# A change to a kernel

A Trainium2 kernel in Tile. Each change is traced through the code before it is run; then its result is given, and at the end why.

## The inputs

From the reference program:

~~~python
kernel_name = 'mk_flamingo_gated_d4_seqx_r8_0dbdb7'
~~~

The reference program's inputs, by name, type and shape:

~~~text
x: float32 [2, 256, 256]
ctx_2048: float32 [2, 512, 256]
mask_BxS2_bk0: bool [2, 512]
g_xattn: float32 [4]
g_ffn: float32 [4]
L0_ffn_W_up: float32 [1024, 256]
L0_ffn_W_gate: float32 [1024, 256]
L0_ffn_W_down: float32 [256, 1024]
L1_xattn_Wq: float32 [256, 2048]
L1_xattn_Wk: float32 [256, 2048]
L1_xattn_Wv: float32 [256, 2048]
L1_xattn_Wo: float32 [2048, 256]
L1_ffn_w_gate_up: float32 [2048, 256]
L1_ffn_w_down: float32 [256, 1024]
L2_xattn_Wq: float32 [256, 256]
L2_xattn_Wg: float32 [256, 256]
L2_xattn_bg: float32 [256]
L2_xattn_Wkv: float32 [512, 256]
L2_xattn_Wo: float32 [256, 256]
L2_ffn_router_w: float32 [256, 8]
L2_ffn_gate_w: float32 [8, 256, 512]
L2_ffn_up_w: float32 [8, 256, 512]
L2_ffn_down_w: float32 [8, 512, 256]
L3_ffn_router: float32 [256, 8]
L3_ffn_w_up_gate: float32 [8, 256, 352]
L3_ffn_w_down: float32 [8, 176, 256]
L3_ffn_shared_w_up_gate: float32 [256, 1408]
L3_ffn_shared_w_down: float32 [704, 256]
~~~

## The kernel

This version passes the check below. Parts that the changes do not touch are left out, as marked.

~~~python
from collections import deque
from contextlib import ExitStack
from functools import partial
import concourse.bass as bass
import concourse.tile as tile
from concourse import mybir
from concourse.masks import make_identity
from concourse._compat import with_exitstack
F32 = mybir.dt.float32
F32R = mybir.dt.float32r
I32 = mybir.dt.int32
U8 = mybir.dt.uint8
# ... lines 13 to 15 left out
P = 128
NT = 4
D = 256
T = NT * P
B = 2
M = 512
# ... lines 22 to 29 left out
EPS = 2.0 ** -12
# ... lines 31 to 38 left out
def flamingo(ctx: ExitStack, tc: tile.TileContext, a: dict, out: bass.AP):
    nc = tc.nc
    def pool(name, bufs, space=None):
        kw = {} if space is None else {"space": space}
# ... lines 43 to 45 left out
    q2 = pool("q2", Q2)
    q1 = pool("q1", 4)
    small = pool("small", 6)
    ps_acc = pool("ps_acc", 2, bass.MemoryType.PSUM)
    x = const.tile([P, NT, D], F32, name="x")
    nat = pool("nat", 1)
    ctx_nat = nat.tile([P, B, 2, 2 * D], F32, tag="nat", name="ctx_nat")
    turned_ctx = pool("turned_ctx", 1)
    ctxT = turned_ctx.tile([P, B, 2, M], F32, tag="ctxT", name="ctxT")
    graw = const.tile([P, 8], F32, name="graw")
    def load_context(queue, tile, b):
        if tile is not ctxT:
            queue.dma_start(tile[:, b], a["ctx"][b * M : (b + 1) * M, :].rearrange("(h p r) d -> p h (r d)", p=P, r=2))
        else:
            queue.dma_start(ctxT[:, b],
                            a["ctxT"][:, b * M : (b + 1) * M].rearrange("(k p) m -> p k m", p=P))
# ... lines 62 to 65 left out
    load_context(nc.sync, ctxT, 0)
    nc.scalar.dma_start(graw[:, 0:4], a["g_xattn"].partition_broadcast(P))
    nc.scalar.dma_start(graw[:, 4:8], a["g_ffn"].partition_broadcast(P))
    slab = pool("slab", 1)
    def pair(i, name, dtype=F32):
        return slab.tile([P, 2, WCOLS], dtype, tag=f"p{i}", name=name)
# ... lines 72 to 75 left out
    def load_group(g):
        w = pair((0, 1, 2, 0)[g], "w1").rearrange("p s c -> p (s c)")
# ... lines 78 to 80 left out
    w0 = pair(5, "w0")
# ... lines 82 to 84 left out
    load_context(nc.sync, ctxT, 1)
    w0_q = pair(2, "w0_q")
    l0_w.append(load(w0_q[:, 0, :], "l0_down"))
    l1_w = [load_group(0), load_group(1)]
    mask_words = const.tile([P, 2], I32, name="mask_words")
# ... lines 90 to 105 left out
    busy = ps_acc.tile([P, P], F32, tag="acc", name="busy")
    for _ in range(WARM):
        nc.tensor.matmul(busy, lhsT=ones, rhs=ones, start=True, stop=True)
    before = const.tile([P, P], F32R, name="before")
    nc.gpsimd.affine_select(out=before, in_=ones, compare_op=ALU.is_gt, fill=0.0, base=0,
# ... lines 111 to 139 left out
    def behind(i, j, reason):
        tc.add_manual_dep(i.ins, j.ins.name, mybir.DependencyInfo(
            mybir.DependencyClass.NoSync, mybir.DependencyReason.DATA), reason=reason)
    turn = [0]
    def evict(dst, src):
        turn[0] ^= 1
        if turn[0]:
            nc.vector.tensor_copy(dst, src)
        else:
            nc.scalar.copy(dst, src)
    pending = deque()
    def later(fn, lag=2):
        pending.append(fn)
# ... lines 153 to 157 left out
    line, pool_line, pe_line = [], [], []
    def inline(i, line=line):
        if line:
            if line[-1] is not None:
                behind(i, line[-1], "in the order of the text")
            line[:] = [i]
# ... lines 164 to 175 left out
    def norm_tiles(take, xn=None):
        ready = 0 if xn is None else NT
        if xn is None:
            xn = q4.tile([P, NT, D], F32, tag="q4", name="xn")
        for n in range(NT):
# ... lines 181 to 183 left out
            for k in range(2):
                inline(nc.tensor.transpose(tr[:, k, :], xn[:, n, k * P : (k + 1) * P], ident), pe_line)
# ... lines 186 to 189 left out
    def batch(t, k, ts=slice(0, T)):
        return t[:, ts.start // 256 : ts.stop // 256, k, :]
    def normed_T(keep=False):
        xT = q4.tile([P, B, 2, 256], F32, tag="q4", name="xT")
        xn = norm_tiles(lambda n, tr: nc.scalar.copy(tokens(xT, n), tr))
# ... lines 195 to 201 left out
    def mm(shape=None):
        return ps_mm.tile(shape or [P, 512], F32, tag="mm", name="mm")
    def chain(dst, pairs):
        for i, (lhsT, rhs) in enumerate(pairs):
            inline(nc.tensor.matmul(dst, lhsT=lhsT, rhs=rhs, start=(i == 0), stop=(i == len(pairs) - 1)), pe_line)
    def add_to_x(n, acc, scalar, cols=slice(0, D)):
        return inline(nc.vector.scalar_tensor_tensor(x[:, n, cols], acc, scalar, x[:, n, cols], ALU.mult, ALU.add))
    def softmax_rows(scores, total):
        nmax = small.tile([P, 1], F32, tag="nmax", name="nmax")
        nc.vector.reduce_max(nmax, scores, axis=AX.X, negate=True)
        pr = q2.tile([P, M], F32, tag="q2", name="prob")
# ... lines 213 to 215 left out
    def load_table(fn, last, why):
        t = small.tile([P, 1], F32, tag="warm", name="warm", bufs=1)
        behind(nc.scalar.activation(t, eps_ln, fn), last, why)
    def hidden(xT, chunks, act_w, lin_w, hT, both_w=None, pause=lambda ci, b: False):
        ps = {}
        for ci, (off, sz), ts in by_batch(chunks):
            if sz == 64:
                p = mm()
                chain(p, [(both_w(k), batch(xT, k)) for k in range(2)])
                s = q2.tile([P, T], F32, tag="q2", name="silu")
# ... lines 226 to 228 left out
            if ci not in ps:
                ps[ci] = mm(), mm()
            pa, pb = ps[ci]
            for w, p in ((act_w, pa), (lin_w, pb)):
                chain(p[:sz, ts], [(w(k, off, sz), batch(xT, k, ts)) for k in range(2)])
            if ts.stop == T:
                s = q2.tile([P, T], F32, tag="q2", name="silu")
                silus[:] = [nc.scalar.activation(s[:sz, :], pa[:sz, :], AF.Silu)]
                nc.vector.tensor_mul(hT[ci // 2][:sz, ci % 2, :], s[:sz, :], pb[:sz, :])
            if pause(ci, ts.stop // T):
# ... lines 239 to 241 left out
    def down(hT, chunks, w, scalar, tiles=range(NT)):
        for n in tiles:
            acc = ps_acc.tile([P, D], F32, tag="acc", name="acc")
            chain(acc, [(hT[ci // 2][hidden_rows(sz), ci % 2, n * P : (n + 1) * P], w(ci, hidden_rows(sz)))
                        for ci, (_, sz) in enumerate(chunks)])
            add_to_x(n, acc, scalar(n))
    signs, scales, bounds, parts = [], [], [], []
    def ternary_sum(w):
        part = small.tile([P, 1], F32, tag="tq", name="tq_part")
        inline(nc.vector.tensor_reduce(part, w, AX.X, ALU.add, apply_absolute_value=True))
        parts.append(part)
    def ternary_total(tot, w):
        return nc.tensor.matmul(tot, lhsT=ones, rhs=parts[w], start=True, stop=True)
    def ternary_scale(tot):
# ... lines 256 to 259 left out
        scales.append(sc[:, 0:1])
        bounds.append(sc)
    below = deque()
    def ternary_below(w):
        for i in range(2):
# ... lines 265 to 267 left out
            below.append((wi, sc, t))
    def ternary_signs():
        for _ in range(2):
            wi, sc, t = below.popleft()
            signs.append(q4.tile([P, 1024], F32R, tag="q4", name="signs"))
            inline(nc.vector.scalar_tensor_tensor(signs[-1], wi, sc[:, 1:2], t, ALU.is_gt, ALU.subtract))
    def halves(hi, lo, v):
        top = q2.tile([P, T], F32, tag="q2", name="top")
        nc.vector.tensor_scalar(top.bitcast(I32), v.bitcast(I32), -4096, None, ALU.bitwise_and)
        nc.scalar.copy(hi, top)
# ... lines 278 to 284 left out
    vo = pair(3, "vo").rearrange("p s (x h i c) -> p s x h i c", x=4, i=2, c=32)
    ctxT_rows = ctxT.rearrange("p b k (i r) -> p b k i r", r=2)
    line.append(None)
# ... lines 288 to 301 left out
    for n in range(2):
# ... lines 303 to 308 left out
        stats.append((mv[:, 0:1], rstd))
# ... lines 310 to 312 left out
    pool_line.append(last_const)
    load_table(AF.Exp, root, "one table after the other")
# ... lines 315 to 323 left out
    def in_turn(i):
        if pe_last:
            behind(i, pe_last[-1], "in turn, as each change of tiling drains the array")
        pe_last[:] = [i]
    def l0_scores(n, i, half):
        b, hf = n // 2, n % 2
        ps = [ps_l0.tile([P, 2, D], F32, tag="s0", name="s0") for _ in range(4)]
# ... lines 331 to 336 left out
        es = [q2.tile([P, 2, D], F32, tag="q2", name="e0") for _ in range(4)]
        for j in range(4):
            exps.append(nc.scalar.activation(es[j], ps[j], AF.Exp))
# ... lines 340 to 354 left out
    def l0_exchange(mixed, scale=False, end=False):
        p = ps_acc.tile([P, 2, D], F32, tag="acc", name="den") if end else ps_l0.tile([P, 2, D], F32, tag="s0", name="den")
# ... lines 357 to 361 left out
    def l0_finish(n, den, mixed):
        r = q1.tile([P, D], F32, tag="q1", name="r0")
        inline(nc.vector.reciprocal(r, den))
        sums.append(mixed[:, 1, :])
# ... lines 366 to 369 left out
    mixed, acc, es, stats, sums = {}, {}, {}, {}, []
    for s in range(18):
        n = s // 4
        if s < 16:
            es[s] = l0_scores(n, s // 2 % 2, s % 2)
        if 1 <= s <= 16:
            m, i, half = (s - 1) // 4, (s - 1) // 2 % 2, (s - 1) % 2
            if half == 0:
                acc[m, i] = ps_acc.tile([P, D], F32, tag="acc", name="acc")
            l0_values(m, i, half, es.pop(s - 1), acc[m, i])
        if s == 0:
            ternary_sum(l0_w[0])
            ternary_sum(l0_w[1])
        if s == 3:
            behind(nc.scalar.activation(tg, graw, AF.Tanh), exps[-5], "with the table of exponentials")
            p = ps_l0.tile([P, 2, D], F32, tag="s0", name="tot")
            for w in range(2):
                in_turn(ternary_total(p[:, w, 0:1], w))
            for w in range(2):
                ternary_scale(p[:, w, 0:1])
            ternary_below(0)
            value_columns(1)
            queries([2, 3], rest)
        if s % 4 == 2 and s < 16:
            mixed[n] = q2.tile([P, 2, D], F32, tag="q2", name="mixed")
            l0_join(0, acc[n, 0], mixed[n])
            if n == 0:
                rest = [norm_stats(m) for m in (2, 3)]
            else:
                ternary_signs()
        if s % 4 == 0 and s:
            l0_join(1, acc[n - 1, 1], mixed[n - 1])
            if n > 1:
                norm_apply(n - 2, xn0, stats[n - 2])
        if s % 4 == 1 and s > 1:
            den = l0_exchange(mixed[n - 1], n == 2, n == 4)
            r = l0_finish(n - 1, den, mixed[n - 1])
            stats[n - 1] = norm_stats(n - 1)
            if n == 1:
                ternary_sum(l0_w[2])
            if n < 3:
                ternary_below(n)
# ... lines 412 to 418 stand in the diff
    ps_mm = pool("ps_mm", 4, bass.MemoryType.PSUM)
    ps_tr = pool("ps_tr", 2, bass.MemoryType.PSUM)
# ... lines 421 to 446 stand in the diff
        nc.gpsimd.tensor_sub(dst[1], src, t)
        nc.vector.scalar_tensor_tensor(dst[2], dst[1].bitcast(F32), -1.0 / EPS, t, ALU.mult, ALU.add)
    def three(same, cross, left, right):
        for k in range(2):
            for i in range(2):
                inline(nc.tensor.matmul(same, lhsT=left(i, k), rhs=right(i, k), start=(k == 0 and i == 0), stop=(k == 1 and i == 1)), pe_line)
        for k in range(2):
            inline(nc.tensor.matmul(cross, lhsT=left(2, k), rhs=right(2, k), start=(k == 0), stop=(k == 1)), pe_line)
    def joined(dst, same, cross, scale=1.0):
        nc.scalar.mul(dst, cross, -EPS * scale)
        return inline(nc.vector.scalar_tensor_tensor(dst, same, (1.0 + EPS) * scale, dst, ALU.mult, ALU.add))
    def parted(dst, left, right):
        same, cross = mm(), mm()
        three(same, cross, left, right)
        joined(dst, same, cross)
    def head_parts(h, i, w=None):
        if w is None:
            w = q4.tile([P, 3, 2, HD], F32R, tag="q4", name="h_parts")
        t = q2.tile([P, 2, HD], F32, tag="q2", name="h_top")
        weight_parts([w[:, j] for j in range(3)], l1_w[h // 4][i][:, :, (h % 4) * HD : (h % 4 + 1) * HD], t)
        return w
    def wide_parts(w, src, k):
        t = q2.tile([P, 512], F32, tag="q2", name="w_top")
        weight_parts([x[:, k, :] for x in w], src[:, k, :], t)
    def value_tiles():
        return [q4.tile([P, 2, 512], F32R, tag="q4", name="v_parts") for _ in range(3)]
    def keys_half(kT, w, b):
        parted(kT[:, b * M : (b + 1) * M], lambda i, k: w[:, i, k, :], lambda i, k: ctx_parts[i][:, b, k, :])
    def context_tile(mt):
        return lambda i, k: ctx_parts[i][:, mt // 4, k, mt % 4 * P : (mt % 4 + 1) * P]
    def values_tile(v, w, mt):
        parted(v[:, mt, :], context_tile(mt), lambda i, k: w[i][:, k, :])
    def transposed(pr, dst, view=None):
        tr = ps_tr.tile([P, 4, P], F32, tag="tr", name="tr")
        for c in range(4):
            inline(nc.tensor.transpose(tr[:, c, :], pr[:, c * P : (c + 1) * P] if view is None else view(pr, c), ident), pe_line)
        evict(dst, tr)
    def dense_ffn(layer, xT, act, lin, dn, pause):
        aw = act.rearrange("p (k e) -> p k e", k=2)
        lw = lin.rearrange("p (k e) -> p k e", k=2)
        dw = dn.rearrange("p (c d) -> p c d", d=D)
        hT = [q4.tile([P, 2, T], F32, tag="q4", name="hT") for _ in range(4)]
        for _ in hidden(xT, FCH, lambda k, o, s: aw[:, k, o : o + s], lambda k, o, s: lw[:, k, o : o + s], hT, pause=pause):
            pass
        down(hT, FCH, lambda c, s: dw[:, c, :], lambda n: gf(layer))
    def ternary_ffn():
        xs = [q4.tile([P, B, 2, 256], F32R, tag="q4", name="xs") for _ in range(2)]
        def split(n, tr):
            top = q1.tile([P, 2, P], F32, tag="q1", name="topx")
# ... lines 496 to 502 stand in the diff
                inline(nc.tensor.transpose(tr[:, k, :], xn0[:, n, k * P : (k + 1) * P], ident), pe_line)
# ... lines 504 to 514 stand in the diff
                for i in range(2):
                    nc.tensor.matmul(outs[dh], lhsT=w[:, dh * P : (dh + 1) * P], rhs=h[:, i, :],
                                     start=(c == 0 and i == 0), stop=(c == 7 and i == 1))
# ... lines 518 to 534 stand in the diff
                nc.vector.tensor_mul(s, s, ps[c][1])
                h = q4.tile([P, 2, T], F32R, tag="q4", name="hT")
                halves(h[:, 0, :], h[:, 1, :], s)
                later(lambda c=c, h=h: l0_down(c, h), 1)
        flush()
        for dh in range(2):
            p = outs[dh]
            o = q2.tile([P, T], F32, tag="q2", name="o0")
            nc.scalar.copy(o, p)
            tr = ps_tr.tile([P, NT, P], F32, tag="tr", name="tr")
            for n in range(NT):
# ... lines 546 to 551 stand in the diff
        p = mm()
# ... lines 553 to 559 stand in the diff
        whole_keys(0, b)
    xT = q4.tile([P, B, 2, 256], F32, tag="q4", name="xT")
    def turned_x(n, tr):
        nc.scalar.copy(tokens(xT, n), tr)
        if n == 1:
            whole_keys(1, 0)
    norm_tiles(turned_x)
    whole_keys(1, 1)
    def l1_scores(b, qT, kT):
        cols = slice(b * 256, (b + 1) * 256)
        es = []
        for half in range(2):
            s = mm([P, 2, D])
            for k in range(2):
                c = b * M + (2 * half + k) * P
                chain(s[:, k, :], [(kT[:, c : c + P], qT[:, cols])])
            e = q2.tile([P, 2, D], F32, tag="q2", name="e1")
            nc.scalar.activation(e, s, AF.Exp)
            es.append(e)
        t = q2.tile([P, 2, D], F32, tag="q2", name="t1")
        nc.vector.tensor_add(t, es[0], es[1])
        total = q1.tile([P, D], F32, tag="q1", name="total1")
        nc.vector.tensor_add(total, t[:, 0, :], t[:, 1, :])
        return es, total
    def l1_attend(b, hl, v, es, oT):
        acc = ps_acc.tile([P, D], F32, tag="acc", name="acc")
        chain(acc, [(v[:, b * 4 + c, hl * HD : (hl + 1) * HD], es[c // 2][:, c % 2, :]) for c in range(4)])
        nc.scalar.copy(oT[:, b * 256 : (b + 1) * 256], acc)
    def l1_sums(totals):
        den = ps_acc.tile([P, D], F32, tag="acc", name="den1")
        for j, t in enumerate(totals):
            inline(nc.tensor.matmul(den[32 * j : 32 * j + 32, :], lhsT=ones[:, 0:32], rhs=t, start=True, stop=True), pe_line)
        d = q2.tile([P, D], F32, tag="q2", name="d1")
        rows = 32 * len(totals)
        nc.scalar.copy(d[0:rows, :], den[0:rows, :])
        return d
    def l1_scales(sums, part):
        r, g = (small.tile(list(sums.shape), F32, tag=f"{nm}{sums.shape[2]}", name=nm, bufs=2) for nm in ("rsum", "gsum"))
        inline(nc.vector.reciprocal(r, sums))
        inline(nc.vector.tensor_scalar_mul(g, r, gx(1)))
        for t, v in ((all_t, sums), (all_r, r)):
            nc.gpsimd.tensor_add(t[:, 0:part], t[:, 0:part], v.rearrange("p i j -> p (i j)"))
        return g
    def l1_turned(d, groups=4):
        tr = ps_acc.tile([P, 2, P], F32, tag="acc", name="tr1")
        rows = 32 * groups
        for i in range(2):
            inline(nc.tensor.transpose(tr[:, i, 0:rows], d[0:rows, i * P : (i + 1) * P], ident[0:rows, 0:rows]), pe_line)
        sums = small.tile([P, 2, groups], F32, tag=f"sum{groups}", name="sum1", bufs=2)
        nc.scalar.copy(sums, tr[:, :, 0:rows:32])
        return l1_scales(sums, 2 * groups)
    def l1_out(h, oT, tiles=range(NT), tile=lambda: ps_acc.tile([P, 2, D], F32, tag="acc", name="acc")):
# ... lines 612 to 617 left out
        def add(g, n, j=None):
            j = 2 * (h % 2) + n // 2 if j is None else j
# ... lines 620 to 622 left out
    def l1_done(h):
        if h == 3:
            l1_w.append(load_group(3))
        if h == 7:
            w = pair(1, "ffn1")
            ffn1.extend([load(w[:, 0, :], "l1_gate"), load(w[:, 1, :], "l1_up")])
        if h == 11:
            w = pair(2, "ffn1_l2")
            ffn1.extend([load(w[:, 0, :], "l1_down"), load(w[:, 1, :], "l2_attn")])
# ... lines 632 to 636 left out
    def query(h):
        qT = q2.tile([P, T], F32, tag="q2", name="qT")
# ... lines 639 to 643 left out
        same, cross = (ps_tr.tile([P, T], F32, tag="tr", name="q1") for _ in range(2))
# ... lines 645 to 649 left out
    held = w_values = q_next = None
# ... lines 651 to 653 left out
    def parts_of_x(b):
        src = xT[:, b].rearrange("p k t -> p (k t)")
        hi, rest, diff = (t[:, b].rearrange("p k t -> p (k t)") for t in x_parts)
        top, low = (q2.tile([P, 512], F32, tag="q2", name=nm) for nm in ("x_top", "x_low"))
        cut(top, src)
        nc.scalar.copy(hi, top)
        nc.gpsimd.tensor_sub(low, src, top)
        nc.scalar.mul(rest, low, 1.0 / EPS)
        nc.vector.tensor_sub(diff, top, rest.bitcast(F32))
    for h in range(16):
        g, hl = h // 4, h % 4
        v = v_next if hl == 0 else v
        kT = keys.pop(h)
        oTs[h] = q2.tile([P, T], F32, tag="q2", name="oT")
        if hl == 0 and g < 3:
            v_next = l1_values_tile(g + 1)
        ahead = h + 1 in w_keys
        if ahead:
            keys[h + 1] = q4.tile([P, B * M], F32, tag="q4", name="kT")
        for b in range(B):
# ... lines 674 to 689 left out
            if h == 0:
                if b == 0:
                    x_two = turned_ctx.tile([P, 2, B, 2, 256], F32R, tag="ctxT", name="x_two")
# ... lines 693 to 707 left out
            if hl and g < 3:
                n = 2 * (hl - 1) + b
                for mt in ([n], [4, 5], [6, 7])[max(0, n - 3)]:
                    values_tile(v_next, w_values, mt)
        qT = q_next
    for t in (line, pool_line):
        t.append(None)
    on_tr = lambda: ps_tr.tile([P, 2, D], F32, tag="tr", name="wo1")
    on_mm = partial(mm, [P, 2, D])
# ... lines 717 to 721 left out
    den = ps_acc.tile([P, 2, 1], F32, tag="acc", name="den1")
# ... lines 723 to 732 left out
    nc.scalar.copy(sums, den)
# ... lines 734 to 741 left out
    ctx_nat = nat.tile([P, B, 2, 2 * D], F32, tag="nat", name="ctx_nat3")
    ctxT = turned_ctx.tile([P, B, 2, M], F32, tag="ctxT", name="ctxT2")
    for b in range(B):
        load_context(nc.sync, ctxT, b)
    gu2_tiles = {i: pair(i, "gu2") for i in (0, 3, 4, 5)}
# ... lines 747 to 753 left out
    iota_i = q4.tile([P, SL + 1], I32, tag="q4", name="iota_i")
# ... lines 755 to 757 left out
    own_i = small.tile([P, QUADS], I32, tag="own_i", name="own_i", bufs=1)
# ... lines 759 to 772 left out
    ids = small.tile([P, 2 * NT], I32, tag="ids", name="ids", bufs=1)
# ... lines 774 to 777 left out
    def negatives(z):
        t = q2.tile(list(z.shape), F32, tag="q2", name="fm")
# ... lines 780 to 782 left out
    def positives(dst, z, t):
        inline(nc.vector.scalar_tensor_tensor(dst, z, 0.0, t, ALU.max, ALU.add))
    def early_products(mt):
        same, cross = (ps_acc.tile([P, 512], F32, tag="acc", name="kv2") for _ in range(2))
        three(same, cross, context_tile(mt), lambda i, k: w_kv2[i][:, k, :])
        return same, cross
    def early_keys2(mt, same, cross):
        z = q2.tile([P, D], F32, tag="q2", name="z2")
        joined(z, same[:, 0:D], cross[:, 0:D])
        joined(v2[0][:, mt, :, 0:P], *(p[:, D : 2 * D].rearrange("p (k e) -> p k e", k=2) for p in (same, cross)))
        positives(k2[0][:, mt, :], z, negatives(z))
    xT = q4.tile([P, B, 2, 256], F32, tag="q4", name="xT")
    def turned1(n):
        tr = ps_tr.tile([P, 2, P], F32, tag="tr", name="tr")
        for k in range(2):
            inline(nc.tensor.transpose(tr[:, k, :], xn[:, n, k * P : (k + 1) * P], ident), pe_line)
        nc.scalar.copy(tokens(xT, n), tr)
    def pause1(ci, b):
# ... lines 801 to 804 left out
        if (ci, b) == (1, 1):
            for t in (line, pool_line, pe_line):
# ... lines 807 to 815 left out
    def load_dn2(i):
        t = pair(i, "dn2")
        for k in range(2):
            e = len(dn2)
            nc.sync.dma_start(t[:, k, :].rearrange("p (e c) -> p e c", e=2), a["l2_dn_all"][e : e + 2].rearrange("e p c -> p e c"))
            dn2.extend(t[:, k, :].rearrange("p (e c) -> p e c", e=2)[:, i, :] for i in range(2))
    load_dn2(1)
    zero = q2.tile([P, D + 1], F32, tag="q2", name="zero")
    nc.gpsimd.memset(zero, 0.0)
    nc.gpsimd.iota(zero[:, D : D + 1].bitcast(I32), pattern=[[0, 1]], base=4096, channel_multiplier=0)
# ... lines 826 to 831 left out
    load_table(AF.Exp, silus[0], "the table of exponentials with tanh")
    half_bg = small.tile([P, 2], F32, tag="half_bg", name="half_bg", bufs=1)
    behind(nc.gpsimd.tensor_scalar_mul(half_bg, bg, 0.5), l0_pool, "its data come late")
    k2.append(q4.tile([P, 4, D], F32, tag="q4", name="k2"))
    for _ in range(2):
        v2.append(q4.tile([P, 3, 2, P + 1], F32, tag="q4", name="v2"))
        nc.gpsimd.memset(v2[-1][:, :, :, P : P + 1], 1.0)
    kv = q2.tile([P, B, 2, P], F32, tag="q2", name="kv")
    ks = small.tile([P, B, 2, 8], F32, tag="ks2", name="ks2", bufs=1)
    for t in (line, pe_line):
        t.append(None)
    def keys2(mt):
        p = mm()
        chain(p, [(ctxT[:, mt // 4, k, mt % 4 * P : (mt % 4 + 1) * P], wkv2[:, k, :]) for k in range(2)])
        nc.scalar.copy(v2[mt // 3][:, mt % 3, :, 0:P], p[:, D : 2 * D].rearrange("p (k e) -> p k e", k=2))
        return k2[mt // 4][:, mt % 4, :], p[:, 0:D]
    def whole_keys2(mt):
        dst, z = keys2(mt)
        positives(dst, z, negatives(z))
    def products2(w, b):
        p = mm([P, 2, 256])
# ... lines 853 to 861 left out
    def summary2(b):
        for dh in range(2):
            p = ps_acc.tile([P, D], F32, tag="acc", name="acc")
# ... lines 865 to 870 left out
    def sums2(b):
        den = ps_acc.tile([P, 2, 2, 8], F32, tag="acc", name="den2")
# ... lines 873 to 875 left out
        num = mm([P, 2, 256])
# ... lines 877 to 881 left out
        wide_r = q2.tile([P, 2, 16, 16], F32, tag="q2", name="wide_r")
        nc.scalar.copy(wide_r, r.unsqueeze(3).to_broadcast([P, 2, 16, 16]))
# ... lines 884 to 888 left out
    def spread2(wide_r):
        rs = ps_tr.tile([P, 2, 2, P], F32, tag="tr", name="tr")
        for i in range(2):
            for dh in range(2):
                inline(nc.tensor.transpose(rs[:, i, dh, :], wide_r[:, i, dh * P : (dh + 1) * P], ident), pe_line)
# ... lines 894 to 898 left out
    def out2(n):
        acc = ps_tr.tile([P, D], F32, tag="tr", name="acc") if n == 3 else ps_acc.tile([P, D], F32, tag="acc", name="acc")
# ... lines 901 to 912 left out
    norm_tiles(lambda n, tr: nc.scalar.copy(tokens(xT, n), tr), xn)
    qry2 = q4.tile([P, B, 2, 256], F32, tag="q4", name="qry2")
    zs = [products2(wq2, b) for b in range(B)]
    ts = [negatives(z) for z in zs]
    for b in range(B):
        positives(qry2[:, b], zs[b], ts[b])
# ... lines 919 to 938 left out
    def logits2(n):
        tr = ps_tr.tile([P, 2, P], F32, tag="tr", name="tr")
        for k in range(2):
            inline(nc.tensor.transpose(tr[:, k, :], xn[:, n, k * P : (k + 1) * P], ident), pe_line)
        nc.scalar.copy(tokens(xT, n), tr)
# ... lines 944 to 946 left out
    def halves2(n):
        top = q1.tile([P, D], F32, tag="q1", name="topx")
        inline(nc.vector.tensor_scalar(top.bitcast(I32), xn[:, n, :].bitcast(I32), -4096, None, ALU.bitwise_and))
        nc.scalar.copy(xh[:, n, :], top)
# ... lines 951 to 953 left out
    def wide(t, tiles=NT):
        return t.unsqueeze(2).to_broadcast([P, tiles, E])
    def places(place, first, hot, s):
        n = s.start
        terms = [(s, ones_r, first[:, s]), (s, before, hot[:, s])]
# ... lines 959 to 961 left out
        for i, (to, lhsT, rhs) in enumerate(terms):
            inline(nc.tensor.matmul(place[:, to, :], lhsT=lhsT, rhs=rhs, start=(i == 0), stop=(i == len(terms) - 1)), pe_line)
# ... lines 964 to 977 left out
    def there2(n, cols, slot, dst):
        inline(nc.vector.tensor_scalar(dst[:, cols], iota[:, cols.start + 1 : cols.stop + 1], slot[:, n : n + 1], None, ALU.is_equal))
    def gather2(dst, k, cols, tiles=range(NT)):
        for n in tiles:
            for h in (xh, xl):
                inline(nc.tensor.matmul(dst, lhsT=h[:, n, k * P : (k + 1) * P], rhs=there[n][:, cols],
                                        start=(n == 0 and h is xh), stop=(n == NT - 1 and h is xl)), pe_line)
# ... lines 985 to 989 left out
    lgt = mm([P, NT, E])
# ... lines 991 to 997 left out
    place = ps_acc.tile([P, NT, E], F32, tag="acc", name="acc")
# ... lines 999 to 1001 left out
    there = [q4.tile([P, SL], F32R, tag="q4", name="there") for _ in range(NT)]
# ... lines 1003 to 1005 left out
    xs_p = mm(), mm()
# ... lines 1007 to 1009 left out
    for n in (2, 3):
        out2(n)
        stats2.append(norm_stats(n))
    gather_first(1)
    counts = ps_acc.tile([P, 512], F32, tag="acc", name="acc")
    def busy(cols):
        inline(nc.tensor.matmul(counts[:, P : P + cols], lhsT=ident, rhs=iota[:, 0:cols], start=True, stop=True), pe_line)
    busy(384)
    turned = []
    for n in (2, 3):
        norm_apply(n, xn, stats2[n - 2])
        turned.append(logits2(n))
# ... lines 1022 to 1029 left out
    load_table(AF.Silu, last, "the feed-forward's table")
# ... lines 1031 to 1048 left out
    nb, end = etile(), etile()
# ... lines 1050 to 1056 left out
    inline(nc.vector.reduce_sum(end, cum, axis=AX.X))
    inline(nc.vector.tensor_sub(nb, end, nb))
# ... lines 1059 to 1063 left out
    slot = rtile((P, NT))
    inline(nc.vector.reduce_sum(slot, t, axis=AX.X))
# ... lines 1066 to 1068 left out
    inline(nc.vector.tensor_tensor(ended, end.unsqueeze(1).to_broadcast([P, 8, E]),
# ... lines 1070 to 1072 left out
    owner_i = small.tile([P, E], I32, tag="owner_i", name="owner_i", bufs=1)
    inline(nc.vector.tensor_scalar(owner_i, owner, float(E - 1), None, ALU.min))
    _, owners = nc.values_load_multi_w_load_instructions(
        owner_i[0:1, :], engines=[mybir.EngineType.SP], min_val=0, max_val=E - 1,
        skip_runtime_bounds_check_because="a count, cut at 7")
    xsT = [q4.tile([P, SL], F32, tag="q4", name="xsT") for _ in range(2)]
    for k in range(2):
        nc.scalar.copy(xsT[k][:, first], xs_p[k])
    diag = q2.tile([P, NT, P], F32R, tag="q2", name="diag")
    inline(nc.vector.tensor_tensor(diag, ident.unsqueeze(1).to_broadcast([P, NT, P]),
                                   slot.unsqueeze(2).to_broadcast([P, NT, P]), ALU.mult))
    inline(nc.vector.tensor_scalar(fit2, end[:, E - 1 : E], 8.0, None, ALU.is_le))
# ... lines 1085 to 1100 left out
    line.clear()
    row = q2.tile([P, T], F32, tag="q2", name="row")
    def second_rows():
        p = mm([P, 2, SL - 512])
        for k in range(2):
            gather2(p[:, k, :], k, second)
        for k in range(2):
            nc.scalar.copy(xsT[k][:, second], p[:, k, :])
        p = mm()
        chain(p, [(ones_r, diag.rearrange("p n t -> p (n t)"))])
        nc.scalar.copy(row, p)
    def home(q, j):
        return 2 * q + j // 2 if q < 4 else 4 * (q - 4) + j
    def l2_up(q):
        pa, pb = mm(), mm()
        for w, ps in ((0, pa), (1, pb)):
            for k in range(2):
                for j in range(4):
                    inline(nc.tensor.matmul(ps[j * BLK : (j + 1) * BLK, :],
                                            lhsT=xsT[k][:, (4 * q + j) * BLK : (4 * q + j + 1) * BLK],
                                            rhs=gu2[home(q, j)][:, w * 1024 + k * 512 : w * 1024 + (k + 1) * 512], start=(k == 0), stop=(k == 1)), pe_line)
# ... lines 1122 to 1124 left out
        s = q2.tile([P, T], F32, tag="q2", name="silu")
        nc.scalar.activation(s, pa, AF.Silu)
        h = q2.tile([P, T], F32, tag="q2", name="h2")
        nc.vector.tensor_mul(h, s, pb)
        return h
    def l2_turn(h):
        hT = q2.tile([P, 4, P], F32, tag="q2", name="hT2")
        transposed(h, hT)
        return hT
    def l2_down(q, hT):
        acc = ps_tr.tile([P, D], F32, tag="tr", name="acc2")
        for c in range(4):
            for j in range(4):
                inline(nc.tensor.matmul(acc[j * BLK : (j + 1) * BLK, :], lhsT=hT[:, c, j * BLK : (j + 1) * BLK],
                                        rhs=dn2[home(q, j)][:, c * D : (c + 1) * D], start=(c == 0), stop=(c == 3)), pe_line)
# ... lines 1140 to 1144 left out
        nc.vector.tensor_scalar(top.bitcast(I32), acc.bitcast(I32), -4096, None, ALU.bitwise_and)
        o = q2.tile([P, 2, D], F32R, tag="q2", name="o2")
        nc.scalar.copy(o[:, 0, :], top)
        nc.vector.tensor_sub(o[:, 1, :], acc, top)
        return o
    def l2_mask(q):
        back = q2.tile([P, T], F32R, tag="q2", name="back")
        nc.vector.tensor_scalar(back, row, own[:, q : q + 1], None, ALU.is_equal)
        return back
    def l2_back(q, o, back, y):
        for n in range(NT):
            for i in range(2):
                inline(nc.tensor.matmul(y[n // 2][:, n % 2, :], lhsT=back[:, n * P : (n + 1) * P], rhs=o[:, i, :],
                                        start=(q == 0 and n % 2 == 0 and i == 0),
                                        stop=(q == QUADS - 1 and n % 2 == 1 and i == 1)), pe_line)
    y = [ps_acc.tile([P, 2, D], F32, tag="acc", name="y2") for _ in range(2)]
    hTs, os, backs = {}, {}, {}
    for q in range(QUADS + 2):
# ... lines 1163 to 1169 left out
        if q == 4:
            w = pair(0, "sh3")
            sh = [load(w[:, k, :], f"l3_sh{k}") for k in range(2)]
            w = pair(3, "gu3")
            gu3 = [load(w[:, k, :], f"l3_gu{k}") for k in range(2)]
        if q == 5:
            w = pair(4, "gu3")
            gu3 += [load(w[:, k, :], f"l3_gu{2 + k}") for k in range(2)]
            w = pair(5, "dn3")
# ... lines 1179 to 1183 left out
    pe_line.clear()
    late = pair(1, "late").rearrange("p s c -> p (s c)")
# ... lines 1186 to 1191 left out
    behind(nc.gpsimd.tensor_copy(named, mask_u8), l0_pool, "its data come late")
# ... lines 1193 to 1198 left out
    for t in (line, pe_line):
        t.append(None)
    xn = q4.tile([P, NT, D], F32, tag="q4", name="xn")
    xT = q4.tile([P, B, 2, 256], F32, tag="q4", name="xT")
    ctxT_rows3 = ctxT.rearrange("p b k (h i r) -> p b k h i r", h=2, r=2)
# ... lines 1204 to 1207 left out
    def l3_turned(n):
        tr = ps_tr.tile([P, 2, P], F32, tag="tr", name="tr")
        for k in range(2):
            inline(nc.tensor.transpose(tr[:, k, :], xn[:, n, k * P : (k + 1) * P], ident), pe_line)
        nc.scalar.copy(tokens(xT, n), tr)
    def l3_scores(b, ps, ts, halves=(0, 1)):
        for hf in halves:
            for r in range(2):
                chain(ps[hf][:, r, ts], [(ctxT_rows3[:, b, k, hf, :, r], xT[:, b, k, ts]) for k in range(2)])
    def l3_exps(b, ps):
        es = []
        for hf in range(2):
            e = q2.tile([P, 2, D], F32, tag="q2", name="e3")
            for r in range(2):
                exps[:] = [nc.scalar.activation(e[:, r, :], ps[hf][:, r, :], AF.Exp, bias=fill[:, 2 * b + hf, r : r + 1], scale=1.0 / 16.0)]
            es.append(e)
        t = q2.tile([P, 2, D], F32, tag="q2", name="t3")
# ... lines 1225 to 1227 left out
    def l3_sums(b, t):
# ... lines 1229 to 1231 left out
        d, r = (small.tile([P, 2], F32, tag="d3", name="d3", bufs=4) for _ in range(2))
# ... lines 1233 to 1239 left out
    def l3_values(n, es, g):
        acc = ps_acc.tile([P, D], F32, tag="acc", name="acc")
# ... lines 1242 to 1244 left out
    ps3 = [[mm([P, 2, D]) for _ in range(2)] for _ in range(B)]
# ... lines 1246 to 1264 left out
    nc.gpsimd.tensor_copy(ext_all.bitcast(I32)[:, :, D], ids)
    xT = q4.tile([P, B, 2, 256], F32, tag="q4", name="xT")
    def l3_rows(n):
        inline(nc.vector.tensor_scalar(ext[2 * n][:, 0:D], x[:, n, :], *stats3[n], ALU.subtract, ALU.mult))
        nc.scalar.copy(ext[2 * n + 1][:, 0:D], ext[2 * n][:, 0:D])
    def l3_turned2(n):
        tr = ps_tr.tile([P, 2, P], F32, tag="tr", name="tr")
        for k in range(2):
            inline(nc.tensor.transpose(tr[:, k, :], ext[2 * n][:, k * P : (k + 1) * P], ident), pe_line)
        nc.scalar.copy(tokens(xT, n), tr)
# ... lines 1275 to 1291 left out
    lgt = ps_acc.tile([P, NT, E], F32, tag="acc", name="acc")
# ... lines 1293 to 1295 left out
    hS = [q4.tile([P, 2, T], F32, tag="q4", name="hS") for _ in range(3)]
# ... lines 1297 to 1301 left out
    goes = const.tile([P, 2, NT], I32, name="goes")
    slot3 = const.tile([P, 2, NT], F32, name="slot3")
    place = ps_acc.tile([P, NT, E], F32, tag="acc", name="acc")
# ... lines 1305 to 1315 left out
    def scatter(table, index, rows, bound, sent):
# ... lines 1317 to 1320 left out
        sent.append(i)
    def after_all(read, sent):
        for i in sent:
            tc.add_manual_dep(read.ins, i.ins.name, mybir.DependencyInfo(mybir.DependencyClass.Sync, mybir.DependencyReason.DATA),
                              reason="rows of every scatter are read")
    def send3(s):
        full, t = (small.tile([P, 2, E], F32, tag="full3", name="full3", bufs=4) for _ in range(2))
# ... lines 1328 to 1364 left out
    line.clear()
    for _ in shared:
# ... lines 1367 to 1372 left out
    def shared_down(n):
        acc = ps_acc.tile([P, D], F32, tag="acc", name="acc")
        chain(acc, [(hS[c // 2][:, c % 2, n * P : (n + 1) * P], shd[:, c, :]) for c in range(6)])
        return acc
    xgT = pair(2, "xgT")[:, :, 0 : E * CAP]
    xg_rows = xg.rearrange("(g r p) d -> g p r d", p=P, r=2)
    slots = []
    for g in range(5):
        t = q4.tile([P, 2, D + 1], F32, tag="q4", name="xg_sb")
        after_all(nc.sync.dma_start(t, xg_rows[g]), sent)
        slots.append(t)
    def l3_slots(g):
        t = slots[g]
        tr = ps_tr.tile([P, 4, P], F32, tag="tr", name="tr")
        for k in range(2):
            for r in range(2):
                inline(nc.tensor.transpose(tr[:, 2 * k + r, :], t[:, r, k * P : (k + 1) * P], ident), pe_line)
        evict(xgT[:, :, g * 2 * P : (g + 1) * 2 * P], tr.rearrange("p (k r) s -> p k (r s)", k=2))
    def l3_up(q):
        p = mm([P, 2, ICH])
        for k in range(2):
            for j in range(4):
                e = (4 * q + j) * BLK // CAP
                gu = gu3[e // 2].rearrange("p (e k i) -> p e k i", e=2, k=2)[:, e % 2, k]
                inline(nc.tensor.matmul(p[j * BLK : (j + 1) * BLK].rearrange("p w i -> p (w i)"),
                                         lhsT=xgT[:, k, (4 * q + j) * BLK : (4 * q + j + 1) * BLK], rhs=gu,
                                        start=(k == 0), stop=(k == 1)), pe_line)
        s = q2.tile([P, ICH], F32, tag="q2", name="silu3")
# ... lines 1401 to 1403 left out
    def l3_turn(h):
        tr = ps_tr.tile([88, 2, P], F32, tag="tr", name="tr")
        for c in range(2):
            inline(nc.tensor.transpose(tr[:, c, :], h[:, c * 88 : (c + 1) * 88], ident), pe_line)
        hT = q2.tile([88, 2, P], F32, tag="q2", name="hT3")
        evict(hT, tr)
        return hT
    def l3_down(q, hT):
        acc = ps_acc.tile([P, D], F32, tag="acc", name="acc")
        for c in range(2):
            for j in range(4):
                e = (4 * q + j) * BLK // CAP
                dw = dn3[e // 4].rearrange("p (e c d) -> p e c d", e=4, d=D)[:, e % 4, c, :]
                inline(nc.tensor.matmul(acc[j * BLK : (j + 1) * BLK, :], lhsT=hT[:, c, j * BLK : (j + 1) * BLK], rhs=dw,
                                        start=(c == 0), stop=(c == 1)), pe_line)
        o = q1.tile([P, D], F32, tag="q1", name="o3")
        evict(o, acc)
        scatter(yg, slots[q // 2][:, q % 2, D : D + 1].bitcast(I32), o, 2 * T - 1, returned)
    off = small.tile([P, 2], F32, tag="off", name="off", bufs=1)
    behind(nc.vector.tensor_reduce(off[:, 0:1], all_t, AX.X, ALU.max), routed, "not among the routing")
    nc.vector.reciprocal(off[:, 0:1], off[:, 0:1])
    behind(nc.vector.tensor_reduce(off[:, 1:2], all_r, AX.X, ALU.max), routed, "not among the routing")
# ... lines 1426 to 1430 left out
    good = ps_acc.tile([P, D], F32, tag="acc", name="good")
    inline(nc.tensor.matmul(good[:, 0:1], lhsT=ones, rhs=off[:, 0:1], start=True, stop=True), pe_line)
    bad = small.tile([P, 1], I32, tag="bad", name="bad", bufs=1)
# ... lines 1434 to 1456 left out
    line.append(None)
    accs = [shared_down(n) for n in range(2)]
    rows = []
    for n in range(NT):
        o = q2.tile([P, 2, D], F32, tag="q2", name="o3g")
        read = (nc.sync, nc.scalar)[n % 2].dma_start(o, yg[n * 2 * P : (n + 1) * 2 * P, :].rearrange("(p k) d -> p k d", k=2))
        after_all(read, returned)
        rows.append(o)
# ... lines 1465 to 1485 left out
def general(ctx: ExitStack, tc: tile.TileContext, a: dict, out: bass.AP):
    nc = tc.nc
    def pool(name, bufs, space=None):
# ... lines 1489 to 1496 left out
    ps_mm = pool("ps_mm", 4, bass.MemoryType.PSUM)
    ps_tr = pool("ps_tr", 2, bass.MemoryType.PSUM)
    ps_acc = pool("ps_acc", 2, bass.MemoryType.PSUM)
# ... lines 1500 to 1506 left out
    ctxT = const.tile([P, 2, B * M], F32, name="ctxT")
# ... lines 1508 to 1528 left out
    tiles, finished = {}, set()
    def load_more():
        while len(tiles) < len(order):
# ... lines 1532 to 1534 left out
            nm = order[k]
# ... lines 1536 to 1558 left out
    before = const.tile([P, P], F32, name="before")
# ... lines 1560 to 1621 left out
    def mm(shape=None):
        return ps_mm.tile(shape or [P, 512], F32, tag="mm", name="mm")
# ... lines 1624 to 1626 left out
    def add_to_x(n, acc, scalar, cols=slice(0, D)):
# ... lines 1628 to 1644 left out
            acc = ps_acc.tile([P, D], F32, tag="acc", name="acc")
# ... lines 1646 to 1658 left out
    def transposed(pr, dst, view=None):
# ... lines 1660 to 1700 left out
            acc = ps_acc.tile([P, D], F32, tag="acc", name="acc")
# ... lines 1702 to 1721 left out
        for mt in range(8):
# ... lines 1723 to 1735 left out
    v_next = l1_values_of(0)
# ... lines 1737 to 1749 left out
        acc = ps_acc.tile([P, D], F32, tag="acc", name="acc")
# ... lines 1751 to 1755 left out
            acc = ps_acc.tile([P, D], F32, tag="acc", name="acc")
# ... lines 1757 to 1762 left out
    for g in range(4):
        v, oTs = v_next, []
        for hl in range(4):
# ... lines 1766 to 1781 left out
            if hl == 1 and g < 3:
                v_next = l1_values_of(g + 1)
# ... lines 1784 to 1800 left out
    for mt in range(8):
# ... lines 1802 to 1809 left out
            p = ps_acc.tile([P, D], F32, tag="acc", name="acc")
# ... lines 1811 to 1817 left out
    q2 = work.tile([P, 2, T], F32, tag="kT", name="q2")
# ... lines 1819 to 1839 left out
        acc = ps_acc.tile([P, D], F32, tag="acc", name="acc")
# ... lines 1841 to 1844 left out
        p = ps_acc.tile([P, NT, E], F32, tag="acc", name="acc")
# ... lines 1846 to 1908 left out
        acc = ps_acc.tile([P, D], F32, tag="acc", name="acc")
# ... lines 1910 to 1938 left out
    place = ps_acc.tile([P, NT, E], F32, tag="acc", name="acc")
# ... lines 1940 to 2001 left out
        for i, nm in enumerate("qkv"):
# ... lines 2003 to 2024 left out
~~~

## The check

Each version is built for the chip and then run in the instruction-level simulator with its race detector on. The run must end, and the outputs must be finite and agree with the reference within bounds. A version can fail by a data race, a semaphore race, a deadlock, NaN or inf, wrong values, a read of memory that it has not written, or a refusal by the build. The simulator fills memory that was never written with NaN and refuses most reads of bytes that still belong to an earlier tile. Tile gives a tile its slot at its first write; tiles of one tag take their slots in the order in which the code first writes them, while other ready work may be reordered; a deadlock over slots is found when the kernel is built.

## Change 1, to the kernel above

~~~diff
--- before.py
+++ after.py
@@ -412,7 +412,6 @@
             inline(nc.gpsimd.tensor_add(all_t, all_t, sums.pop(0)), pool_line)
             l0_pool = inline(nc.gpsimd.tensor_add(all_r, all_r, r), pool_line)
     norm_apply(3, xn0, stats[3])
-    l0_vector = line[-1]
     line.clear()
     pool_line.clear()
     l0_psum.close()
@@ -421,26 +420,29 @@
     HD = 128
     def l1_values_tile(g):
         return pair(4 + g % 2, "v1").rearrange("p s (m c) -> p (s m) c", m=4)
-    def whole_values(v, mt):
-        p = mm()
+    def whole_values(v, mt, p=None):
+        p = mm() if p is None else p
         chain(p, [(ctxT[:, mt // 4, k, mt % 4 * P : (mt % 4 + 1) * P], l1_w[0][2][:, k, :]) for k in range(2)])
         nc.scalar.copy(v[:, mt, :], p)
     v_next = l1_values_tile(0)
-    for mt in range(5):
-        whole_values(v_next, mt)
+    pe_line.append(None)
+    whole_values(v_next, 0)
     def cut(dst, src):
-        return nc.vector.tensor_scalar(dst.bitcast(I32), src.bitcast(I32), -4096, None, ALU.bitwise_and)
+        nc.vector.tensor_scalar(dst.bitcast(I32), src.bitcast(I32), -4096, None, ALU.bitwise_and)
     ctx_top = nat.tile([P, B, 2, M], F32R, tag="nat", name="ctx_top")
     ctx_rest = pair(3, "ctx_rest", F32R).rearrange("p i (b k m) -> p i b k m", b=B, k=2)
     ctx_parts = [ctx_top, ctx_rest[:, 0], ctx_rest[:, 1]]
-    def context_parts(b, k):
-        src = ctxT[:, b, k, :]
-        t, l = (q2.tile([P, M], F32, tag="q2", name=nm) for nm in ("c_top", "c_low"))
-        behind(cut(t, src), l0_vector, "not among the end of the attention before")
-        nc.scalar.copy(ctx_top[:, b, k, :], t)
-        nc.gpsimd.tensor_sub(l, src, t)
-        nc.scalar.mul(ctx_rest[:, 0, b, k, :], l, 1.0 / EPS)
-        nc.vector.tensor_sub(ctx_rest[:, 1, b, k, :], t, ctx_rest[:, 0, b, k, :].bitcast(F32))
+    def context_parts():
+        w = pair(5, "ctx_w").rearrange("p i (b k m) -> p i b k m", b=B, k=2)
+        for b in range(B):
+            for k in range(2):
+                src = ctxT[:, b, k, :]
+                t, l = (w[:, i, b, k, :] for i in range(2))
+                cut(t, src)
+                nc.scalar.copy(ctx_top[:, b, k, :], t)
+                nc.gpsimd.tensor_sub(l, src, t)
+                nc.scalar.mul(ctx_rest[:, 0, b, k, :], l, 1.0 / EPS)
+                nc.vector.tensor_sub(ctx_rest[:, 1, b, k, :], t, ctx_rest[:, 0, b, k, :].bitcast(F32))
     def weight_parts(dst, src, t):
         cut(t, src)
         nc.scalar.copy(dst[0], t)
@@ -496,7 +498,6 @@
             nc.vector.tensor_scalar(top.bitcast(I32), tr.bitcast(I32), -4096, None, ALU.bitwise_and)
             nc.scalar.copy(tokens(xs[0], n), top)
             nc.vector.tensor_sub(tokens(xs[1], n), tr, top)
-        pe_line.append(None)
         def turned0(n):
             tr = ps_tr.tile([P, 2, P], F32, tag="tr", name="tr")
             for k in range(2):
@@ -504,11 +505,14 @@
             split(n, tr)
         for n in range(2):
             turned0(n)
-        whole_values(v_next, 5)
+        for mt in range(1, 4):
+            whole_values(v_next, mt)
+        turned0(2)
         s2 = small.tile([P, 1], F32, tag="s2", name="s2", bufs=1)
         nc.vector.tensor_mul(s2, scales[1], scales[2])
         nc.vector.tensor_mul(s2, s2, gf(0))
-        outs = [ps_acc.tile([P, T], F32, tag="acc", name="outT") for _ in range(2)]
+        v_acc = ps_acc.tile([P, T], F32, tag="acc", name="v_acc")
+        outs = []
         def l0_down(c, h):
             w = signs[4 + c // 4].rearrange("p (c d) -> p c d", d=D)[:, c % 4, :]
             for dh in range(2):
@@ -518,17 +522,16 @@
         ps = {}
         for c, _, ts in by_batch(FCH):
             if (c, ts.start) == (0, 256):
-                for b in range(B):
-                    for k in range(2):
-                        context_parts(b, k)
-            if (c, ts.stop) == (1, T):
+                turned0(3)
+                whole_values(v_next, 4, v_acc)
+            if c == 2:
                 pe_line.clear()
+            if (c, ts.start) == (1, 256):
+                outs.extend(ps_acc.tile([P, T], F32, tag="acc", name="outT") for _ in range(2))
             if c not in ps:
                 ps[c] = mm(), mm()
             for w, p in zip((0, 2), ps[c]):
                 chain(p[:, ts], [(signs[w + k][:, c * P : (c + 1) * P], batch(h, k, ts)) for k in range(2) for h in xs])
-            if ts.stop == 256:
-                turned0(2 + c)
             if ts.stop == T:
                 s = q2.tile([P, T], F32, tag="q2", name="silu")
                 nc.scalar.activation(s, ps[c][0], AF.Silu, scale=scales[0])
@@ -546,6 +549,7 @@
                 nc.tensor.transpose(tr[:, n, :], o[:, n * P : (n + 1) * P], ident)
             cols = x[:, :, dh * P : (dh + 1) * P]
             nc.vector.scalar_tensor_tensor(cols, tr, s2, cols, ALU.mult, ALU.add)
+    context_parts()
     ternary_ffn()
     l1_w.append(load_group(2))
     def whole_keys(h, b):
@@ -553,7 +557,7 @@
         chain(p, [(l1_w[0][1][:, k, h * HD : (h + 1) * HD], ctxT[:, b, k, :]) for k in range(2)])
         nc.scalar.copy(keys[h][:, b * M : (b + 1) * M], p)
     pe_line.append(None)
-    for mt in (6, 7):
+    for mt in (5, 6, 7):
         whole_values(v_next, mt)
     keys = {h: q4.tile([P, B * M], F32, tag="q4", name="kT") for h in range(2)}
     for b in range(B):
~~~

### Trace

1. Hunks in order.
 - `l0_vector = line[-1]` removed.
 - `whole_values` takes an optional PSUM tile. Value tiles 1 to 4 leave this place, and `pe_line.append(None)` comes before value tile 0.
 - `cut` returns nothing.
 - `context_parts()` loops over b and k itself, with temporaries in `pair(5, "ctx_w")` (slab tag p5) in place of two q2 tiles, and without the manual edge.
 - `pe_line.append(None)` leaves `ternary_ffn`.
 - Value tiles 1 to 3 and `turned0(2)` come before the chunk loop. `v_acc` is a new ps_acc tile, and `outs` starts empty.
 - At (0,256): `turned0(3)` and value tile 4 into `v_acc`. At (1,256): `outs.extend`. `pe_line.clear()` moves to c == 2.
 - `context_parts()` is called before `ternary_ffn()`. Value tile 5 joins 6 and 7 afterwards.

2. Names. `l0_vector` was read by the removed `behind(cut(...), l0_vector, ...)`. Does anything use the value of `cut`? The printed callers, `weight_parts`, `parts_of_x` and the new `context_parts`, discard it. Callers in left-out lines cannot be checked. No printed line is left with a missing name.

3. Shape of `ctx_w`. `pair` gives [P, 2, WCOLS]. `ctx_rest` is the same kind of tile with the same rearrange `"p i (b k m) -> p i b k m"`, and with M=512, B=2, k=2 it needs WCOLS=2048. Thus `w[:, i, b, k, :]` is [P, 512], the shape of `src`. Its default dtype is F32, so `t` bitcasts to I32 for the AND, as the q2 tile did. `tensor_sub(l, src, t)` on gpsimd touches only SBUF. The F32R outputs are still written by `nc.scalar.copy`, `nc.scalar.mul` and `nc.vector.tensor_sub`.

4. Is the p5 slot free? Slab has one buffer per tag, and p5 last held `w0`, the layer-0 weights. Their raw bytes are read by `ternary_sum`, and through `wi` by `ternary_below` and `ternary_signs`. `ternary_below` runs at s=3, 5 and 9 for w=0, 1, 2, while `ternary_signs` runs at s=6, 10 and 14, two tiles each. That makes six signs tiles, and the below queue is empty by s=14, before the loop ends. `l0_down` and the up chains read `signs`, not `w0`. The next printed p5 tile is `l1_values_tile(1)`, made at h=0 and written from h=1, textually after all of `context_parts`. The slot sequence w0, ctx_w, v1 contains no cycle. The slot exists already, so no space is added.

5. Within `ctx_w` the four (b,k) pairs use distinct 512-column regions in both halves. Each region is written before it is read: `cut` writes t, then scalar, gpsimd and the last subtraction read it; gpsimd writes l, then `scalar.mul` reads it. Tile draws semaphores for these cross-engine reads. Removing the NoSync edge affects only placement, since the data dependencies on `ctxT` and the slots remain.

6. `ctx_top` in nat and `ctx_rest` in p3 are now first written before `ternary_ffn`. Their slots were held by `ctx_nat` and `vo`, which belong to the layer-0 attention. The printed part of the ternary feed-forward touches neither. `ctxT` is only read here; its successor `x_two` is created at h == 0.

7. Order of `by_batch`. The old text called `turned0(2 + c)` at `ts.stop == 256`. For correct old reads at (0,256), which need tokens 2 and 3, the sequence must be (0,0), (1,0), (0,256), (1,256), then whole chunks. In the new text `turned0(0)`, `turned0(1)` and `turned0(2)` precede the loop. The trips (0,0) and (1,0) read batch 0, tokens 0 and 1, which are ready. Trip (0,256) calls `turned0(3)` before its chain, so tokens 2 and 3 are written. Trip (1,256) reads the same. No xs bytes are read before they are written.

8. `outs` is empty at first: could `l0_down` index it too early? At (0,256) `ts.stop == T`, so `later(..., 1)` queues c=0. The body of `later` past its append is left out; `lag=1` names one pending item allowed to stay. On that reading the queue holds one and runs nothing. At (1,256) `outs.extend` comes first, then c=1 is queued and c=0 runs, finding two tiles. The condition holds once, so `outs` has exactly two entries. The closure reads the list by name and sees the extension. An eager `later` would fail here, but its exact comparison is unseen.

9. PSUM. ps_mm 4, ps_tr 2 and ps_acc 2 make eight banks. mm order: value tile 0, then 1, 2, 3, then two tiles for ps[0] and two for ps[1]. The first four are freed one by one by `nc.scalar.copy(v[:, mt, :], p)`, which waits on nothing later. `v_acc` is [P, 512] F32, 2 KiB, one bank, and matches the 512-wide chain. In ps_acc the sequence is v_acc, outs[0], outs[1] over two slots. outs[0] takes the other slot and outs[1] takes v_acc's after value tile 4's copy. That copy needs only the matmuls at (0,256).

10. Can the longer pe_line close a cycle? The line now runs value 0, turned0(0), turned0(1), values 1 to 3, turned0(2), (0,0), (1,0), turned0(3), value 4, (0,256), (1,256), and is cleared at c == 2. Each edge points backward in text, and slots are granted in the same order. ps_tr for turned0(2) waits for the split of turned0(0), which is DVE and ACT work with no later PE dependency. ps[2] waits for the silu and multiply of ps[0], whose chains sit earlier in the line. `l0_down` is outside the line. No backward wait appears.

11. Batch halves of one ps[c] bank: the `start` of the second half clears bits, not data, over the bank, as the Trainium skill's PSUM page states. Half 0 has finished accumulating in (0,0) or (1,0), so its sum stays. The two `outs` tiles hold groups in separate banks. Outcome: correct sums.

12. Value tiles: 0, then 1 to 3, then 4, then 5 to 7, each once, into p4 viewed as eight rows of 512. `l1_w[0][2]` lies in group 0's tile (p0) and is not replaced by `load_group(2)` (p2). All eight rows are written before the head loop reads `v`.

13. Weighing. The riskiest new accesses are the p5 temporaries, closed by the queue emptying at s=14, and `outs[dh]`, closed by the extension at (1,256) ahead of the first lagged `l0_down`. PSUM counts and PE order close as well. What remains is unseen users of `cut`'s result and the unseen body of `later`. The forecast is a run that ends with matching outputs.

Verdict before the run: it passes the check (chance of passing: 88 in 100).

### Result

The version passed the check. It also gave the right result on a Trainium2 chip.

## Why change 1 passed

A near version deadlocked:

~~~text
DeadlockException: Deadlock detected!
Tile w1_1834 (needed by I-1835, InstDMACopy from kernel.py::78) is waiting for a slot of tag 'p0' of pool 'slab' (bufs=1); all of that tag's slots are held by w1_99.
Tile ffn1_2346 (needed by I-2347, InstDMACopy from kernel.py::74) is waiting for a slot of tag 'p1' of pool 'slab' (bufs=1); all of that tag's slots are held by w1_101.
Tile ffn1_l2_2845 (needed by I-2846, InstDMACopy from kernel.py::74) is waiting for a slot of tag 'p2' of pool 'slab' (bufs=1); all of that tag's slots are held by w1_1123.
[cut]
~~~

From that version to this one:

~~~diff
--- before.py
+++ after.py
@@ -421,6 +421,6 @@
     def l1_values_tile(g):
         return pair(4 + g % 2, "v1").rearrange("p s (m c) -> p (s m) c", m=4)
-    def whole_values(v, mt):
-        p = mm()
+    def whole_values(v, mt, p=None):
+        p = mm() if p is None else p
         chain(p, [(ctxT[:, mt // 4, k, mt % 4 * P : (mt % 4 + 1) * P], l1_w[0][2][:, k, :]) for k in range(2)])
         nc.scalar.copy(v[:, mt, :], p)
@@ -512,5 +512,6 @@
         nc.vector.tensor_mul(s2, scales[1], scales[2])
         nc.vector.tensor_mul(s2, s2, gf(0))
-        outs = [ps_acc.tile([P, T], F32, tag="acc", name="outT") for _ in range(2)]
+        v_acc = ps_acc.tile([P, T], F32, tag="acc", name="v_acc")
+        outs = []
         def l0_down(c, h):
             w = signs[4 + c // 4].rearrange("p (c d) -> p c d", d=D)[:, c % 4, :]
@@ -523,7 +524,9 @@
             if (c, ts.start) == (0, 256):
                 turned0(3)
-                whole_values(v_next, 4)
+                whole_values(v_next, 4, v_acc)
             if c == 2:
                 pe_line.clear()
+            if (c, ts.start) == (1, 256):
+                outs.extend(ps_acc.tile([P, T], F32, tag="acc", name="outT") for _ in range(2))
             if c not in ps:
                 ps[c] = mm(), mm()
~~~

The place most likely to break is value tile 4. Its chain stands on `pe_line` between the first-half chains of `ps[0]` and `ps[1]` and their second halves. `ps_mm` has 4 slots. By the `turned0` calls of the old text, the trips run (0,0), (1,0), (0,256), (1,256). The first two trips take 2 + 2 slots, so all four are held.

The near version called `whole_values(v_next, 4)`, whose `mm()` needs a fifth slot. A slot returns only after `ps[0]` is finished at (0,256) and read by the silu and multiply. `inline(..., pe_line)` puts that chain behind value tile 4's matmuls. The tile waits for the chain and the chain for the tile.

Here `whole_values(v_next, 4, v_acc)` takes a `ps_acc` slot. Of its two slots one goes to `v_acc` and one to the first `outs` tile. The second `outs` tile needs only value tile 4's copy, which depends on nothing later.

The near run's printed entries are slab waits on `p0`, `p1` and `p2`, which are likely downstream: later loads wait for weights whose readers never get scheduled. The text is cut before any `mm` line, so the `mm` pair is read from the differing lines. The deciding rule comes from the code: pool size plus `pe_line` order, with slots given at first write.

The trace in hindsight. The forecast was right. Steps 9 and 10 decided it: they place `v_acc` in `ps_acc`, list the `pe_line` order and find no backward wait. They do not say that a fifth `mm()` between (1,0) and (0,256) would close a cycle, so the reason for the `v_acc` detour goes unstated. Steps 2 and 8 rested on left-out lines: other users of the value of `cut`, and the body of `later`. Step 7 inferred the `by_batch` order from the removed `turned0(2 + c)`. The pass settles that no left-out line breaks the build or the values, and the chip run also gave the right result.

To carry over. When a PSUM tile is inserted between the halves of chains that stay open, count the open tiles of its tag against `bufs`, and check whether the order forced on the PE queue puts the chain that frees a slot behind the new tile.
